# A change to a kernel

A Trainium2 kernel in raw Bass. Each change is traced through the code before it is run; then its result is given, and at the end why.

## The inputs

From the reference program:

~~~python
kernel_name = 'mk_vit_tower_d1_tok_img1024_r4_e19257'
~~~

The reference program's inputs, by name, type and shape:

~~~text
x: float32 [32, 3, 64, 64]
L0_tok_W: float32 [256, 768]
L0_tok_b: float32 [256]
L0_tok_pos_emb: float32 [16, 256]
L0_attn_W_kqv: float32 [256, 768]
L0_attn_b_kqv: float32 [768]
L0_attn_W_proj: float32 [256, 256]
L0_attn_b_proj: float32 [256]
L0_attn_slopes: float32 [16]
L0_ffn_fast_b: float32 [16, 16]
L0_ffn_w_fc: float32 [1024, 256]
L0_ffn_w_proj: float32 [256, 1024]
L0_ffn_u: float32 [1024, 16]
L0_ffn_v: float32 [16, 256]
L0_ffn_gate: float32 []
~~~

## The kernel

This version passes the check below. Parts that the changes do not touch are left out, as marked.

~~~python
from contextlib import ExitStack
import numpy as np
import concourse.bass as bass
from concourse import mybir
F32 = mybir.dt.float32
F32R = mybir.dt.float32r
BF16 = mybir.dt.bfloat16
ALU = mybir.AluOpType
ACT = mybir.ActivationFunctionType
AX = mybir.AxisListType
P = 128
IMAGES, CH, IMG, PATCH = 32, 3, 64, 16
SIDE = IMG // PATCH
S = SIDE * SIDE
TOK = IMAGES * S
FEAT = CH * PATCH * PATCH
E = 256
H, D = 16, 16
HID, RANK = 1024, 16
KF, KE, KH = FEAT // P, E // P, HID // P
HALVES = 2
HT = TOK // HALVES
BH = HT // P
BLOCKS = TOK // P
IPB = P // S
HPG = P // D
GRP = H // HPG
PAIR = 32
# ... lines 29 to 43 left out
C_GATE = C_SLOPE + H
# ... lines 45 to 48 left out
def build_program(nc, head, pos, tail, consts, w_q, w_k, w_v, w_fc, w_mlp, w_proj, proj_bias, u_t0, v_t0,
                  out_t):
    with ExitStack() as ctx:
        def sb(name, shape, dt=F32):
            return ctx.enter_context(nc.sbuf_tensor(name, shape, dt))
        def sem(name):
            return ctx.enter_context(nc.semaphore(name))
        psum = ctx.enter_context(nc.psum_tensor("psum", [P, 8, 512], F32))
# ... lines 57 to 71 stand in the diff
        rel = const_sb[:, C_REL:C_REL + S]
        neg = const_sb[:, C_NEG:C_NEG + S]
        img_mask = const_sb[:, C_IMG:C_IMG + 2]
        slope = const_sb[:, C_SLOPE:C_SLOPE + H]
        gate = const_sb[:, C_GATE:C_GATE + 1]
# ... lines 77 to 82 stand in the diff
        ident_bf = sb("ident_bf", [P, P], BF16)
        ident_r = sb("ident_r", [P, P], F32R)
        alibi = sb("alibi", [P, H, S])
        alibi_hi = sb("alibi_hi", [P, H, S], F32R)
        alibi_lo = sb("alibi_lo", [P, H, S], F32R)
        kqv_hi = sb("kqv_hi", [P, 3, KE, E], F32R)
        kqv_lo = sb("kqv_lo", [P, 3, KE, E], F32R)
        v_fold = sb("v_fold", [P, KE, 4, 2, RANK], F32R)
        fc_sum = sb("fc_sum", [P, KH])
        mlp_sum = sb("mlp_sum", [P, KE])
        fc_scale = sb("fc_scale", [P, 4, KH])
        mlp_scale = sb("mlp_scale", [P, 3, KE])
        fc_over = sb("fc_over", [P, KH, E], BF16)
        fc_under = sb("fc_under", [P, KH, E], BF16)
        mlp_over = sb("mlp_over", [P, KE, HID], BF16)
# ... lines 98 to 104 stand in the diff
        h1 = sb("h1", [P, BLOCKS, E])
        h2 = h1
        bn6 = sb("bn6", [P, 2, BLOCKS, 6])
        mv = sb("mv", [P, 2, BLOCKS, 2])
        std = sb("std", [P, 2, BLOCKS])
        rstd = sb("rstd", [P, 2, BLOCKS])
        z = sb("z", [P, BLOCKS, E])
        zt_hi = [sb(f"zt_hi{f}", [P, KE, HT], F32R) for f in range(HALVES)]
# ... lines 113 to 129 left out
        RING, PART_RING = 4, 3
# ... lines 131 to 138 left out
        tok_ps = [bank[b][:, 0:E] for b in range(BLOCKS)]
        zt_ps = [bank[4], bank[5]]
        q_ps = [bank[6], bank[3]]
# ... lines 142 to 148 stand in the diff
        ut_ps = [bank[4], bank[5]]
        mlpt_ps = [psum[:, i:i + 2, :] for i in (2, 6)]
        z2t_ps = [bank[2], bank[3]]
        h2t_ps = [bank[3], bank[6]]
        low_ps = [bank[1][:, 0:HT], bank[4][:, 0:HT]]
        FCB = [bank[i] for i in (0, 2, 1, 0, 5, 1, 2, 0)]
        mlp_ps = [[bank[7][:, m * HT:(m + 1) * HT] for m in range(KE)],
                  [bank[3][:, 0:HT], bank[6][:, 0:HT]]]
        head_in = [sem(f"head_in{i}") for i in range(KF)]
        pos_in = sem("pos_in")
        tail_in = [sem(f"tail_in{i}") for i in range(BH)]
        const_in = sem("const_in")
# ... lines 161 to 195 stand in the diff
        rstd1 = sem("rstd1")
        z1_ready = sem("z1_ready")
        residual_ready = sem("residual_ready")
        zt_turned = sem("zt_turned")
        zt_hi_ready = sem("zt_hi_ready")
# ... lines 201 to 205 left out
        k_copied = sem("k_copied")
# ... lines 207 to 221 left out
        o_done = sem("o_done")
        h2_ready = sem("h2_ready")
        bn2 = sem("bn2")
        var2 = sem("var2")
        std2 = sem("std2")
        rstd2 = sem("rstd2")
        z2_ready = sem("z2_ready")
# ... lines 229 to 243 left out
        out_ready = sem("out_ready")
        block = ctx.enter_context(nc.Block())
        WARM_PRODUCTS = 14
# ... lines 247 to 265 stand in the diff
                sp.dma_start(fc_sb[:, half, :], w_fc[:, half, :]).then_inc(fc_in[i], 16)
# ... lines 267 to 273 stand in the diff
                    sp.wait_ge(out_ready, f * KE + m + 1)
                    sp.dma_start(out_t[m * P:(m + 1) * P, f * HT:(f + 1) * HT],
                                 out_sb[:, f, m, :]).then_inc(out_done, 16)
            sp.wait_ge(out_done, 16 * HALVES * KE)
        @block.tensor
        def _(pe):
# ... lines 280 to 287 stand in the diff
                    for k in range(KE):
                        mm = pe.transpose(dst[:, k * HT + b * P:k * HT + (b + 1) * P],
                                          src[:, f * BH + b, k * P:(k + 1) * P], ident)
                mm.then_inc(signal, 1)
            def qkv(f, which, ps, w_hi, w_lo, signal):
                pe.wait_ge(w_hi, 1)
                pe.wait_ge(w_lo, 1)
                pe.wait_ge(zt_hi_ready, f + 1)
                pe.wait_ge(zt_lo_ready, f + 1)
                for g in range(GRP):
                    c = slice(g * P, (g + 1) * P)
                    for k in range(KE):
                        hi, lo = kqv_hi[:, which, k, c], kqv_lo[:, which, k, c]
                        for i, (w, part) in enumerate(((hi, zt_hi), (hi, zt_lo), (lo, zt_hi))):
                            mm = pe.matmul(ps[f][:, g * HT:(g + 1) * HT], w, part[f][:, k, :],
# ... lines 303 to 308 left out
            def value(f):
                pe.wait_ge(v_w_hi, 1)
                pe.wait_ge(v_w_lo, 1)
                pe.wait_ge(zt_hi_ready, f + 1)
                pe.wait_ge(zt_lo_ready, f + 1)
                for b in range(BH):
                    t = slice(b * P, (b + 1) * P)
                    for k in range(KE):
                        hi, lo = kqv_hi[:, V, k, :], kqv_lo[:, V, k, :]
                        for i, (part, w) in enumerate(((zt_hi, hi), (zt_hi, lo), (zt_lo, hi))):
                            mm = pe.matmul(v_ps[f][:, b * E:(b + 1) * E], part[f][:, k, t], w,
                                           start=k == 0 and i == 0, stop=k == KE - 1 and i == 2)
                mm.then_inc(v_done, 1)
# ... lines 322 to 329 left out
            def scores(f):
# ... lines 331 to 334 left out
                for b in range(BH):
                    for g in range(GRP):
                        c = (b * GRP + g) * QUAD * S
                        for j in range(PPB):
                            n = b * PPB + j
                            for i in range(2):
                                for r in range(2):
                                    rows = slice(r * 64, (r + 1) * 64)
                                    mm = pe.matmul(
# ... lines 344 to 348 left out
            def values(f):
                pe.wait_ge(v_copied, f + 1)
                for b in range(BH):
                    pe.wait_ge(pt_ready, f * BH + b + 1)
                    for g in range(GRP):
                        for i in range(QUAD):
# ... lines 355 to 357 left out
                            for j in range(PPB):
                                keys = slice(j * PAIR, (j + 1) * PAIR)
                                mm = pe.matmul(y_ps[f][i * PAIR:(i + 1) * PAIR, j, c:c + 2 * PAIR],
# ... lines 361 to 363 left out
                mm.then_inc(y_done, 1)
            def project(f):
                pe.wait_ge(proj_in, 16)
                pe.wait_ge(yt_ready, f + 1)
                for b in range(BH):
                    for g in range(GRP):
# ... lines 370 to 381 stand in the diff
                    for m in range(4):
                        mm = pe.transpose(ut_ps[i][:, m * P:(m + 1) * P],
                                          u_fold[:, 4 * i + m, :, :, :, :].bitcast(F32), ident)
                    mm.then_inc(ut_turned, 1)
# ... lines 386 to 395 stand in the diff
                            mm = pe.matmul(fct_ps[i][:, k, m * P:(m + 1) * P], part[:, 4 * i + m, k * P:(k + 1) * P],
# ... lines 397 to 403 stand in the diff
                    for o in range(KE):
                        c = (m % 2 * KE + o) * P
                        for n, part in enumerate((mlp_over, mlp_under)):
                            mm = pe.matmul(mlpt_ps[i][:, m // 2, c:c + P], part[:, o, h], ident_bf[:, :],
                                           start=n == 0, stop=n == 1)
                mm.then_inc(mlpt_turned, 1)
            def low_rank(f):
                pe.wait_ge(fold_step, 3)
                pe.wait_ge(z2t_hi_ready, f + 1)
                pe.wait_ge(z2t_lo_ready, f + 1)
                for k in range(KE):
                    for i, part in enumerate((z2t_hi, z2t_lo)):
                        mm = pe.matmul(low_ps[f], v_fold[:, k, :, :, :], part[f][:, k, :],
                                       start=k == 0 and i == 0, stop=k == KE - 1 and i == 1)
                mm.then_inc(low_done, 1)
            def hidden_main(f, j):
                n = f * STEPS + j
                pe.wait_ge(fct_ready, j // 2 + 1)
                for a in range(2):
                    m = 2 * j + a
                    for k in range(KE):
                        for i, part in enumerate((z2t_hi, z2t_lo)):
                            pe.matmul(FCB[n][:, a * HT:(a + 1) * HT], fc_t[:, k, m * P:(m + 1) * P],
                                      part[f][:, k, :], start=a == 0 and k == 0 and i == 0, stop=False,
                                      skip_group_check=True)
            def hidden_low(f, j):
                pe.wait_ge(ut_ready, 2)
                pe.wait_ge(low_ready, f + 1)
                n = f * STEPS + j
                for a in range(2):
                    m = 2 * j + a
                    mm = pe.matmul(FCB[n][:, a * HT:(a + 1) * HT], u_t[:, m * P:(m + 1) * P],
                                   low_t[:, f, :], start=False, stop=True, skip_group_check=True)
                mm.then_inc(fc_done, 1)
            def hidden(f, j):
                hidden_main(f, j)
                hidden_low(f, j)
            def mlp_out(f, j):
# ... lines 442 to 450 left out
                for a, m in order:
                    w = mlp_t[:, 2 * j + a, m * P:(m + 1) * P]
                    for i, part in enumerate((sq_hi, sq_lo)):
                        mm = pe.matmul(mlp_ps[f][m], w, part[:, n % RING, a, :],
                                       start=j == 0 and a == 0 and i == 0 and (m == 0 or f == 1),
                                       stop=last and a == 1 and i == 1, skip_group_check=True)
                    if last and a == 1 and m == 0:
                        mm.then_inc(mlp_tile, 1)
                mm.then_inc(mlp_step, 1)
            pe.wait_ge(warm_set, 1)
            for _ in range(WARM_PRODUCTS):
                pe.matmul(bank[7][:, 0:HT], warm[:, 0:P], warm[:, :], start=True, stop=True)
            for k in range(LAST):
# ... lines 464 to 472 stand in the diff
                    mm = embed(k, b)
# ... lines 474 to 509 stand in the diff
            pe.wait_ge(q_copied, 2)
# ... lines 511 to 517 stand in the diff
            pe.wait_ge(duo_ready, 3)
            turn_fc(1)
# ... lines 520 to 534 left out
            hidden(0, 2)
            pe.wait_ge(h2t_ready, 1)
            turn(1, z, z2t_ps[1], z2_ready, z2t_turned)
            pe.wait_ge(relu_ready, 2)
            hidden(0, 3)
            pe.wait_ge(mlpt_ready, 2)
# ... lines 541 to 548 stand in the diff
            hidden(1, 2)
            pe.wait_ge(relu_ready, 8)
            hidden(1, 3)
# ... lines 552 to 558 left out
        def _(act):
            act.wait_ge(eps_set, 1)
            nc.scalar.activation(table_junk[:, :], eps_sb[:, :], ACT.Sqrt)
            def norm_std(b, which, var_ready, std_ready):
                act.wait_ge(var_ready, b + 1)
                nc.scalar.activation(std[:, which, b:b + 1], mv[:, which, b, 1:2], ACT.Sqrt,
                                     bias=eps_sb[:, 0:1]).then_inc(std_ready, 1)
            def weight_high(which, arrived, ready):
                act.wait_ge(arrived, 16)
                nc.scalar.activation(kqv_hi[:, which, :, :], kqv_sb[:, which, :, :], ACT.Copy).then_inc(ready, 1)
            def copy_out(dst, src, turned, count, ready):
                act.wait_ge(turned, count)
                nc.scalar.activation(dst, src, ACT.Copy).then_inc(ready, 1)
            def fc_overs(tiles):
                act.wait_ge(fc_scaled, 3)
# ... lines 574 to 590 stand in the diff
            def mlp_signs(i):
                act.wait_ge(mlpt_turned, i + 1)
                nc.scalar.activation(mlp_t[:, 4 * i:4 * i + 4, :].rearrange("p (a b) e -> p a (b e)", a=2), mlpt_ps[i],
                                     ACT.Sign).then_inc(mlpt_ready, 1)
            def query_copy(f):
# ... lines 596 to 598 left out
                for g in range(GRP):
                    src = q_ps[f][:, g * HT:(g + 1) * HT].rearrange("p (n i s) -> p n i s", i=2, s=S)
# ... lines 601 to 609 left out
            def key_spread(f, heads):
                act.wait_ge(k_copied, f + 1)
                src = k_sb[:, f, :, :].rearrange("p g (n s) -> p (g n) s", s=S)
                for h in heads:
                    last = nc.scalar.activation(k_spread[:, f, :, h, :], src, ACT.Copy, scale=quad_mask[:, h:h + 1])
                last.then_inc(k_spread_act, 1)
            def exponentials(f):
                act.wait_ge(shift_ready, f + 1)
                nc.scalar.activation(prob[:, f, :, :], shifted[:, f, :, :], ACT.Exp,
                                     scale=float(D) ** -0.5).then_inc(prob_ready, 1)
            def value_copy(f):
                act.wait_ge(v_done, f + 1)
                nc.scalar.activation(v_sb2[:, f, :, :], v_ps[f].rearrange("p (b e) -> p b e", b=BH),
                                     ACT.Copy).then_inc(v_copied, 1)
            def duo_rows(f):
# ... lines 625 to 627 left out
                src = y_ps[f].rearrange("p j (g b h q) -> p g j b h q", g=GRP, h=2, q=PAIR)
                dst = y_duo[:, :, :, :, :, :].rearrange("p h g b j q -> p h g j b q")
                for g in range(GRP):
                    nc.scalar.activation(dst[:, 0, g], src[:, g, :, :, 0, :], ACT.Identity, scale=duo_mask[:, 0:1],
                                         bias=v_bias[:, g:g + 1]).then_inc(duo_ready, 1)
# ... lines 633 to 641 stand in the diff
            weight_high(Q, q_in, q_w_hi)
# ... lines 643 to 674 stand in the diff
            mlp_signs(0)
            copy_out(z2t_hi[0][:, :, :], z2t_ps[0][:, :], z2t_turned, 1, z2t_hi_ready)
            duo_rows(1)
            def low_high(f):
                act.wait_ge(low_done, f + 1)
                nc.scalar.activation(low_t[:, f, :], low_ps[f], ACT.Copy).then_inc(low_hi_ready, 1)
# ... lines 681 to 709 left out
        def _(dve):
            dve.memset(warm[:, :], 0.0).then_inc(warm_set, 1)
            dve.memset(eps_sb[:, :], EPS).then_inc(eps_set, 1)
            def fc_sums(i):
                tiles = slice(i * KH // 2, (i + 1) * KH // 2)
                dve.wait_ge(fc_in[i], 16)
                dve.tensor_reduce(fc_sum[:, tiles], fc_sb[:, tiles, :], AX.X, ALU.add,
                                  apply_absolute_value=True).then_inc(fc_summed, 1)
            def scales(sums, scale, n, length, summed, scaled):
                dve.wait_ge(summed, n)
                dve.tensor_scalar(scale[:, 0, :], sums[:, :], 1.0 / length, EPS, ALU.mult,
                                  ALU.max).then_inc(scaled, 1)
                dve.wait_ge(scaled, 1)
                dve.tensor_scalar(scale[:, 1, :], scale[:, 0, :], 0.5, None, ALU.mult).then_inc(scaled, 1)
                dve.tensor_scalar(scale[:, 2, :], scale[:, 0, :], -0.5, None, ALU.mult).then_inc(scaled, 1)
            def fc_overs(tiles):
                dve.wait_ge(fc_scaled, 3)
# ... lines 727 to 755 stand in the diff
            def zt_low(f):
                low_part(zt_lo[f][:, :, :], zt_ps[f][:, :].rearrange("p (k t) -> p k t", k=KE), zt_hi[f][:, :, :],
                         f + 1, zt_hi_ready, zt_lo_ready)
# ... lines 759 to 761 left out
            def key_copy(f):
                dve.wait_ge(k_done, f + 1)
                dve.tensor_tensor(k_sb[:, f, :, :], k_ps[f].rearrange("p (g t) -> p g t", g=GRP),
                                  k_bias.rearrange("p (g o) -> p g o", o=1).broadcast_to([P, GRP, HT]),
                                  ALU.add).then_inc(k_copied, 1)
            def key_spread(f, heads):
                dve.wait_ge(k_copied, f + 1)
                src = k_sb[:, f, :, :].rearrange("p g (n s) -> p (g n) s", s=S)
                for h in heads:
                    last = dve.tensor_scalar(k_spread[:, f, :, h, :], src, quad_mask[:, h:h + 1], None, ALU.mult)
                last.then_inc(k_spread_dve, 1)
            def per_row(t, f):
                return t[:, f, :].rearrange("p (n o) -> p n o", o=1).broadcast_to([P, SCORES, S])
            def softmax_shift(f):
# ... lines 776 to 780 left out
                dve.tensor_tensor(shifted[:, f, :, :].rearrange("p (r n) s -> p r n s", r=2), rows_,
                                  max_.broadcast_to([P, 2, SCORES // 2, S]), ALU.subtract).then_inc(shift_ready, 1)
            def softmax_sum(f):
                dve.wait_ge(prob_ready, f + 1)
                dve.tensor_reduce(ssum[:, f, :], prob[:, f, :, :], AX.X, ALU.add).then_inc(sum_ready, 1)
                dve.wait_ge(sum_ready, f + 1)
                dve.reciprocal(srec[:, f, :], ssum[:, f, :]).then_inc(recip_ready, 1)
            def softmax_divide(f):
                dve.wait_ge(recip_ready, f + 1)
                if f > 0:
                    dve.wait_ge(pt_ready, BH * f)
# ... lines 792 to 797 stand in the diff
                    dve.transpose(prob_t[:, f, :, b, :, :], src[:, :, b, :, :]).then_inc(pt_ready, 1)
            def rows_sum(f):
                dve.wait_ge(duo_ready, 3 * f + 3)
                even, odd = (y_duo[:, h, :, :, :, :].rearrange("p g b j q -> p (g b j q)") for h in range(2))
# ... lines 802 to 813 stand in the diff
                rows = slice(FOLD // 2, FOLD)
                dve.tensor_tensor(low_t[rows, f, :], low_ps[f][rows, :], low_t[rows, f, :].bitcast(F32),
                                  ALU.subtract).then_inc(low_ready, 1)
# ... lines 817 to 824 left out
            def square(n):
# ... lines 826 to 829 left out
                dve.tensor_tensor(sq[:, r, :, :], relu[:, r, :, :], relu[:, r, :, :], ALU.mult).then_inc(sq_ready, 1)
# ... lines 831 to 834 left out
                low_part(sq_lo[:, n % RING, :, :], sq[:, n % PART_RING, :, :], sq_hi[:, n % RING, :, :], n + 1,
                         sq_hi_ready, sq_lo_ready)
# ... lines 837 to 868 stand in the diff
            normalise2(1)
            z2t_low(0)
# ... lines 871 to 884 left out
                for m in range(KE):
                    result(f, m)
# ... lines 887 to 892 stand in the diff
                pool.tensor_scalar(ident_r[:, :], ident, 1.0, 1.0, ALU.mult, ALU.mult).then_inc(identr_done, 1)
                pool.tensor_scalar(ident_bf[:, :], ident, 1.0, 1.0, ALU.mult, ALU.mult).then_inc(identbf_done, 1)
                pool.tensor_tensor(alibi[:, :, :], rel_, slope.rearrange("p (h o) -> p h o", o=1).broadcast_to(
                    [P, H, S]), ALU.mult).then_inc(alibi_step, 1)
                pool.wait_ge(alibi_step, 1)
                pool.tensor_tensor(alibi[:, :, :], alibi[:, :, :], neg_, ALU.add).then_inc(alibi_step, 1)
            def bias_parts():
                pool.wait_ge(alibi_step, 2)
                pool.tensor_scalar(alibi_hi[:, :, :], alibi[:, :, :], 1.0, 1.0, ALU.mult,
                                   ALU.mult).then_inc(alibi_step, 1)
                pool.wait_ge(alibi_step, 3)
                pool.tensor_tensor(alibi_lo[:, :, :], alibi[:, :, :], alibi_hi[:, :, :].bitcast(F32),
                                   ALU.subtract).then_inc(alibi_step, 1)
            def weight_low(which, hi_ready, signal):
# ... lines 907 to 919 stand in the diff
            def key_spread(f, heads):
                pool.wait_ge(k_copied, f + 1)
                src = k_sb[:, f, :, :].rearrange("p g (n s) -> p (g n) s", s=S)
                for h in heads:
                    last = pool.tensor_scalar(k_spread[:, f, :, h, :], src, quad_mask[:, h:h + 1], 1.0,
                                              ALU.mult, ALU.mult)
                last.then_inc(k_spread_pool, 1)
            def square(n):
# ... lines 928 to 931 left out
                pool.tensor_tensor(sq[:, r, :, :], relu[:, r, :, :], relu[:, r, :, :],
                                   ALU.mult).then_inc(sq_pool, 1)
# ... lines 934 to 937 left out
                pool.tensor_tensor(sq_lo[:, n % RING, :, :], sq[:, r, :, :], sq_hi[:, n % RING, :, :].bitcast(F32),
                                   ALU.subtract).then_inc(sq_lo_pool, 1)
            def unders(w, scale, dst, tiles, scaled, signal):
                pool.wait_ge(scaled, 3)
# ... lines 942 to 953 stand in the diff
                                              ALU.mult, ALU.mult)
                last.then_inc(fold_step, 1)
            def hidden_factors():
                hi, lo = u_fold[:, :, 0, 0, 0, :], u_fold[:, :, 0, 1, 0, :]
                pool.wait_ge(u_step, 2)
                pool.tensor_scalar(hi, u_scaled[:, :, :], 1.0, 1.0, ALU.mult, ALU.mult).then_inc(u_step, 1)
                pool.wait_ge(u_step, 3)
                pool.tensor_tensor(lo, u_scaled[:, :, :], hi.bitcast(F32), ALU.subtract).then_inc(u_step, 1)
                pool.wait_ge(u_step, 4)
                pool.tensor_scalar(u_fold[:, :, 0, :, 1, :], u_fold[:, :, 0, :, 0, :].bitcast(F32), 1.0, 1.0,
                                   ALU.mult, ALU.mult).then_inc(u_step, 1)
                pool.wait_ge(u_step, 5)
                pool.tensor_scalar(u_fold[:, :, 1, :, :, :].rearrange("p m a b r -> p m (a b r)"),
                                   u_fold[:, :, 0, :, :, :].rearrange("p m a b r -> p m (a b r)").bitcast(F32),
                                   1.0, 1.0, ALU.mult, ALU.mult).then_inc(u_step, 1)
# ... lines 969 to 979 stand in the diff
def shape_constants():
    p = np.arange(P)
    key, query = np.arange(S)[None, :], (p % S)[:, None]
    seen = key <= query
    c = np.zeros((P, C_END), np.float32)
    c[:, C_ID:C_ID + P] = np.eye(P)
    c[:, C_DUO:C_DUO + 2] = p[:, None] // D % 2 == np.arange(2)[None, :]
    c[:, C_QUAD:C_QUAD + QUAD] = p[:, None] // D % QUAD == np.arange(QUAD)[None, :]
    c[:, C_IMG:C_IMG + 2] = p[:, None] // S % 2 == np.arange(2)[None, :]
# ... lines 989 to 997 stand in the diff
    import concourse.bacc as bacc
    from concourse.bass_utils import run_bass_kernel_spmd
    a = np.asarray
    def by_partition(w):
        return w.reshape(-1, P, w.shape[-1]).transpose(1, 0, 2)
    patches = a(x).reshape(IMAGES, CH, SIDE, PATCH, SIDE, PATCH).transpose(1, 3, 5, 0, 2, 4)
    x_t = by_partition(patches.reshape(FEAT, TOK))
    w_k, w_q, w_v = (by_partition(w) for w in np.split(a(L0_attn_W_kqv), 3, axis=1))
    b_k, b_q, b_v = (b.reshape(GRP, P) for b in np.split(a(L0_attn_b_kqv), 3))
# ... lines 1007 to 1009 left out
    consts[:, C_QB:C_KB] = b_q.T
    consts[:, C_KB:C_VB] = b_k.T
# ... lines 1012 to 1018 stand in the diff
        "w_fc": by_partition(a(L0_ffn_w_fc)),
# ... lines 1020 to 1027 stand in the diff
    args = {n: nc.dram_tensor(n, t.shape, mybir.dt.from_np(t.dtype), kind="ExternalInput").ap()
            for n, t in arrays.items()}
    out_t = nc.dram_tensor("out_t", (E, TOK), F32, kind="ExternalOutput").ap()
    build_program(nc, out_t=out_t, **args)
    got = run_bass_kernel_spmd(nc, [arrays], core_ids=[0])
    return a(got.results[0]["out_t"]).T.reshape(IMAGES, S, E)
~~~

## The check

Each version is built for the chip and then run in the instruction-level simulator with its race detector on. The run must end, and the outputs must be finite and agree with the reference within bounds. A version can fail by a data race, a semaphore race, a deadlock, NaN or inf, wrong values, a read of memory that it has not written, or a refusal by the build. The simulator fills memory that was never written with NaN and refuses most reads of bytes that still belong to an earlier tile.

## Change 1, to the kernel above

~~~diff
--- before.py
+++ after.py
@@ -57,15 +57,16 @@
         bank = [psum[:, i, :] for i in range(8)]
         head_sb = sb("head_sb", [P, KF, HT + E])
         tail_sb = sb("tail_sb", [P, BH, KF, P])
-        pos_sb = sb("pos_sb", [S + 1, P + E])
+        pos_sb = sb("pos_sb", [P, 2, E])
         const_sb = sb("const_sb", [P, C_END])
         kqv_sb = sb("kqv_sb", [P, 3, KE, E])
         proj_sb = sb("proj_sb", [P, KE, E])
         proj_bias_sb = sb("proj_bias_sb", [P, E])
         fc_sb = sb("fc_sb", [P, KH, E])
         mlp_sb = sb("mlp_sb", [P, KE, HID])
-        u_sb = sb("u_sb", [RANK, HID + RANK])
-        v_sb = sb("v_sb", [P, KE, RANK])
+        u_sb = sb("u_sb", [P, KH, RANK])
+        v_sb = sb("v_sb", [RANK, E + RANK])
+        vf_sb = sb("vf_sb", [P, KE, RANK])
         ident = const_sb[:, C_ID:C_ID + P]
         duo_mask = const_sb[:, C_DUO:C_DUO + 2]
         quad_mask = const_sb[:, C_QUAD:C_QUAD + QUAD]
@@ -77,6 +78,7 @@
         q_bias = const_sb[:, C_QB:C_QB + GRP]
         k_bias = const_sb[:, C_KB:C_KB + GRP]
         v_bias = const_sb[:, C_VB:C_END]
+        posb = pos_sb[:, 0, :]
         warm = sb("warm", [P, HT], BF16)
         table_junk = sb("table_junk", [P, 1])
         eps_sb = sb("eps_sb", [P, 1])
@@ -98,7 +100,6 @@
         mlp_under = sb("mlp_under", [P, KE, HID], BF16)
         fc_t = sb("fc_t", [P, KE, HID], F32R)
         mlp_t = sb("mlp_t", [P, KH, E], F32R)
-        uf_sb = sb("uf_sb", [P, KH, RANK])
         u_scaled = sb("u_scaled", [P, KH, RANK])
         u_fold = sb("u_fold", [P, KH, 2, 2, 2, RANK], F32R)
         u_t = sb("u_t", [FOLD, HID], F32R)
@@ -142,7 +143,7 @@
         k_ps = [bank[7], bank[7]]
         v_ps = [bank[0], bank[6]]
         s_ps = [psum[:, 1:3, 0:HT], psum[:, 4:6, 0:HT]]
-        uf_ps = bank[4][:, 0:KH * RANK]
+        vf_ps = bank[0][:, 0:KE * RANK]
         y_ps = [psum[:, 0:4, 0:HT], psum[:, 4:8, 0:HT]]
         o_ps = [bank[b][:, 0:E] for b in (0, 1, 4, 5)]
         fct_ps = [psum[:, i:i + 2, :] for i in (6, 2)]
@@ -161,35 +162,36 @@
         q_in, k_in, v_in = sem("q_in"), sem("k_in"), sem("v_in")
         fc_in = [sem(f"fc_in{i}") for i in range(2)]
         mlp_in = [sem(f"mlp_in{i}") for i in range(KE)]
-        small_in, v0_in = sem("small_in"), sem("v0_in")
+        u_in, v0_in = sem("u_in"), sem("v0_in")
         proj_in = sem("proj_in")
         proj_bias_in = sem("proj_bias_in")
         out_done = sem("out_done")
         warm_set = sem("warm_set")
         eps_set = sem("eps_set")
         q_zero = sem("q_zero")
-        h1_copied = sem("h1_copied")
+        posb_done = sem("posb_done")
         identr_done = sem("identr_done")
         identbf_done = sem("identbf_done")
         alibi_step = sem("alibi_step")
         q_w_hi, k_w_hi, v_w_hi = sem("q_w_hi"), sem("k_w_hi"), sem("v_w_hi")
         q_w_lo, k_w_lo, v_w_lo = sem("q_w_lo"), sem("k_w_lo"), sem("v_w_lo")
         fold_step = sem("fold_step")
-        fc_summed = sem("fc_summed")
+        fc_summed, fc_summed_act = sem("fc_summed"), sem("fc_summed_act")
         fc_scaled = sem("fc_scaled")
         mlp_summed = sem("mlp_summed")
         mlp_scaled = sem("mlp_scaled")
         fc_over_act, fc_over_dve, fc_under_pool = sem("fc_over_act"), sem("fc_over_dve"), sem("fc_under_pool")
-        mlp_over_act, mlp_under_pool = sem("mlp_over_act"), sem("mlp_under_pool")
+        mlp_over_pool, mlp_under_pool = sem("mlp_over_pool"), sem("mlp_under_pool")
         fct_turned = sem("fct_turned")
         fct_ready = sem("fct_ready")
         mlpt_turned = sem("mlpt_turned")
         mlpt_ready = sem("mlpt_ready")
-        uf_done, uf_copied = sem("uf_done"), sem("uf_copied")
+        vf_done, vf_copied = sem("vf_done"), sem("vf_copied")
         u_step = sem("u_step")
         ut_turned = sem("ut_turned")
         ut_ready = sem("ut_ready")
         tok_done = sem("tok_done")
+        h1_ready = sem("h1_ready")
         bn1 = sem("bn1")
         var1 = sem("var1")
         std1 = sem("std1")
@@ -247,19 +249,19 @@
         STEPS = KH // 2
         LAST = KF - 2
         Q, K, V = 0, 1, 2
-        FC_DVE = 4
+        FC_DVE = 2
         @block.sync
         def _(sp):
             for k in range(KF):
                 if k == LAST:
-                    sp.dma_start(pos_sb[:, :], pos).then_inc(pos_in, 16)
+                    sp.dma_start(pos_sb[:, :, :], pos).then_inc(pos_in, 16)
                 sp.dma_start(head_sb[:, k, :], head[:, k, :]).then_inc(head_in[k], 16)
             sp.dma_start(tail_sb[:, 0, :, :], tail[:, 0, :, :]).then_inc(tail_in[0], 16)
             sp.dma_start(const_sb[:, :], consts).then_inc(const_in, 16)
             sp.dma_start(tail_sb[:, 1, :, :], tail[:, 1, :, :]).then_inc(tail_in[1], 16)
             sp.dma_start(kqv_sb[:, K, :, :], w_k).then_inc(k_in, 16)
             sp.dma_start(kqv_sb[:, Q, :, :], w_q).then_inc(q_in, 16)
-            sp.dma_start(u_sb[:, :], u_t0).then_inc(small_in, 16)
+            sp.dma_start(v_sb[:, :], v_t0).then_inc(v0_in, 16)
             sp.dma_start(kqv_sb[:, V, :, :], w_v).then_inc(v_in, 16)
             for i in range(2):
                 half = slice(i * KH // 2, (i + 1) * KH // 2)
@@ -267,7 +269,7 @@
             sp.dma_start(proj_bias_sb[:, :], proj_bias.broadcast_to([P, E])).then_inc(proj_bias_in, 16)
             for o in range(KE):
                 sp.dma_start(mlp_sb[:, o, :], w_mlp[:, o, :]).then_inc(mlp_in[o], 16)
-            sp.dma_start(v_sb[:, :, :], v_t0).then_inc(v0_in, 16)
+            sp.dma_start(u_sb[:, :, :], u_t0).then_inc(u_in, 16)
             sp.dma_start(proj_sb[:, :, :], w_proj).then_inc(proj_in, 16)
             for f in range(HALVES):
                 for m in range(KE):
@@ -280,8 +282,6 @@
             def embed(k, b):
                 lhs = head_sb[:, k, b * P:(b + 1) * P] if b < BH else tail_sb[:, b - BH, k, :]
                 return pe.matmul(tok_ps[b], lhs, head_sb[:, k, HT:HT + E], start=k == 0, stop=k == KF - 1)
-            def positions(b):
-                return pe.matmul(tok_ps[b], pos_sb[:, 0:P], pos_sb[:, P:P + E], start=False, stop=False)
             def turn(f, src, dst, ready, signal):
                 for b in range(BH):
                     pe.wait_ge(ready, f * BH + b + 1)
@@ -370,12 +370,12 @@
                         mm = pe.matmul(o_ps[f * BH + b], yt[:, f, g, b * P:(b + 1) * P], proj_sb[:, g, :],
                                        start=g == 0, stop=g == GRP - 1)
                     mm.then_inc(o_done, 1)
-            def fold_u():
-                pe.wait_ge(small_in, 16)
-                for m in range(KH):
-                    mm = pe.matmul(uf_ps[:, m * RANK:(m + 1) * RANK], u_sb[:, m * P:(m + 1) * P], u_sb[:, HID:HID + RANK],
+            def fold_v():
+                pe.wait_ge(v0_in, 16)
+                for k in range(KE):
+                    mm = pe.matmul(vf_ps[:, k * RANK:(k + 1) * RANK], v_sb[:, k * P:(k + 1) * P], v_sb[:, E:E + RANK],
                                    start=True, stop=True)
-                mm.then_inc(uf_done, 1)
+                mm.then_inc(vf_done, 1)
             def turn_u():
                 pe.wait_ge(u_step, 6)
                 for i in range(2):
@@ -386,10 +386,8 @@
             def turn_fc(i):
                 pe.wait_ge(identbf_done, 1)
                 pe.wait_ge(fc_under_pool, KH // 2 * (i + 1))
-                if i == 0:
-                    pe.wait_ge(fc_over_dve, FC_DVE)
-                else:
-                    pe.wait_ge(fc_over_act, KH - FC_DVE)
+                pe.wait_ge(fc_over_dve, FC_DVE)
+                pe.wait_ge(fc_over_act, KH // 2 * (i + 1) - FC_DVE)
                 for k in range(KE):
                     for m in range(4):
                         for n, part in enumerate((fc_over, fc_under)):
@@ -397,7 +395,7 @@
                                            ident_bf[:, :], start=n == 0, stop=n == 1)
                 mm.then_inc(fct_turned, 1)
             def turn_mlp(i):
-                pe.wait_ge(mlp_over_act, KE)
+                pe.wait_ge(mlp_over_pool, KE)
                 pe.wait_ge(mlp_under_pool, KE)
                 for m in range(4):
                     h = slice((4 * i + m) * P, (4 * i + m + 1) * P)
@@ -464,9 +462,6 @@
                 pe.wait_ge(head_in[k], 16)
                 for b in range(BH):
                     embed(k, b)
-            pe.wait_ge(pos_in, 16)
-            for b in range(BH):
-                positions(b)
             for b in range(BH):
                 for k in range(LAST, KF):
                     pe.wait_ge(head_in[k], 16)
@@ -474,36 +469,27 @@
                 mm.then_inc(tok_done, 1)
             pe.wait_ge(tail_in[0], 16)
             for k in range(KF):
-                if k == 1:
-                    positions(2)
                 mm = embed(k, 2)
             mm.then_inc(tok_done, 1)
-            pe.wait_ge(tail_in[1], 16)
-            for k in range(1):
-                embed(k, 3)
             pe.wait_ge(const_in, 16)
             turn(0, z, zt_ps[0], z1_ready, zt_turned)
-            positions(3)
-            for k in range(1, 3):
-                embed(k, 3)
+            pe.wait_ge(tail_in[1], 16)
+            for k in range(KF):
+                mm = embed(k, 3)
+            mm.then_inc(tok_done, 1)
             key(0)
             query(0)
-            for k in range(3, KF):
-                mm = embed(k, 3)
-            mm.then_inc(tok_done, 1)
-            pe.wait_ge(h1_copied, 2)
+            fold_v()
+            turn(1, z, zt_ps[1], z1_ready, zt_turned)
+            pe.wait_ge(vf_copied, 1)
+            value(0)
             score_bias(0)
             scores(0)
-            turn(1, z, zt_ps[1], z1_ready, zt_turned)
-            value(0)
-            fold_u()
             pe.wait_ge(k_copied, 1)
             key(1)
-            pe.wait_ge(h1_copied, 3)
             query(1)
             pe.wait_ge(q_copied, 1)
             value(1)
-            pe.wait_ge(uf_copied, 1)
             score_bias(1)
             scores(1)
             pe.wait_ge(shift_ready, 1)
@@ -511,7 +497,6 @@
             pe.wait_ge(v_copied, 1)
             values(0)
             pe.wait_ge(v_copied, 2)
-            pe.wait_ge(k_copied, 2)
             turn_fc(0)
             pe.wait_ge(shift_ready, 2)
             turn_u()
@@ -541,8 +526,9 @@
             turn(1, h2, h2t_ps[1], h2_ready, h2t_turned)
             mlp_out(0, 0)
             low_rank(1)
-            hidden(1, 0)
+            hidden_main(1, 0)
             mlp_out(0, 1)
+            hidden_low(1, 0)
             pe.wait_ge(relu_ready, 6)
             hidden(1, 1)
             mlp_out(0, 2)
@@ -574,17 +560,19 @@
                 for m in tiles:
                     nc.scalar.activation(fc_over[:, m, :], fc_sb[:, m, :], ACT.Relu,
                                          bias=fc_scale[:, 2, m:m + 1]).then_inc(fc_over_act, 1)
+            def fc_sums(tiles):
+                act.wait_ge(fc_in[1], 16)
+                for m in tiles:
+                    if m > tiles[0]:
+                        act.wait_ge(fc_summed_act, m - tiles[0])
+                    nc.scalar.activation(mlp_under[:, 0, 0:E], fc_sb[:, m, :], ACT.Abs,
+                                         accum_out=fc_sum[:, m:m + 1]).then_inc(fc_summed_act, 1)
             def mlp_sums(o):
                 act.wait_ge(mlp_in[o], 16)
                 if o > 0:
                     act.wait_ge(mlp_summed, o)
                 nc.scalar.activation(mlp_over[:, 0, :], mlp_sb[:, o, :], ACT.Abs,
                                      accum_out=mlp_sum[:, o:o + 1]).then_inc(mlp_summed, 1)
-            def mlp_overs(o):
-                act.wait_ge(mlp_scaled, 3)
-                act.wait_ge(mlp_summed, KE)
-                nc.scalar.activation(mlp_over[:, o, :], mlp_sb[:, o, :], ACT.Relu,
-                                     bias=mlp_scale[:, 2, o:o + 1]).then_inc(mlp_over_act, 1)
             def fc_signs(i):
                 act.wait_ge(fct_turned, i + 1)
                 nc.scalar.activation(fc_t[:, :, i * 512:(i + 1) * 512], fct_ps[i], ACT.Sign).then_inc(fct_ready, 1)
@@ -633,9 +621,6 @@
                 src = y_ps[f].rearrange("p j (c h q) -> p j c h q", h=2, q=PAIR)
                 dst = y_duo[:, 1, :, :, :, :].rearrange("p g b j q -> p j (g b) q")
                 nc.scalar.activation(dst, src[:, :, :, 1, :], ACT.Copy, scale=duo_mask[:, 1:2]).then_inc(duo_ready, 1)
-            def rows_copy(b, n):
-                act.wait_ge(z1_ready, b + n)
-                nc.scalar.activation(h1[:, b:b + n, :], psum[:, b:b + n, 0:E], ACT.Copy).then_inc(h1_copied, 1)
             norm_std(0, 0, var1, std1)
             norm_std(1, 0, var1, std1)
             weight_high(K, k_in, k_w_hi)
@@ -643,32 +628,28 @@
             copy_out(zt_hi[0][:, :, :], zt_ps[0][:, :], zt_turned, 1, zt_hi_ready)
             norm_std(2, 0, var1, std1)
             weight_high(V, v_in, v_w_hi)
-            rows_copy(0, 2)
-            rows_copy(2, 1)
+            norm_std(3, 0, var1, std1)
             key_spread(0, (0,))
             query_copy(0)
-            norm_std(3, 0, var1, std1)
+            copy_out(vf_sb[:, :, :], vf_ps.rearrange("p (k r) -> p k r", r=RANK), vf_done, 1, vf_copied)
+            copy_out(zt_hi[1][:, :, :], zt_ps[1][:, :], zt_turned, 2, zt_hi_ready)
+            fc_sums(range(KH // 2, KH))
+            value_copy(0)
             nc.scalar.activation(table_junk[:, :], eps_sb[:, :], ACT.Exp)
+            exponentials(0)
             mlp_sums(0)
-            copy_out(zt_hi[1][:, :, :], zt_ps[1][:, :], zt_turned, 2, zt_hi_ready)
-            exponentials(0)
-            value_copy(0)
-            rows_copy(3, 1)
-            copy_out(uf_sb[:, :, :], uf_ps.rearrange("p (m r) -> p m r", r=RANK), uf_done, 1, uf_copied)
             mlp_sums(1)
             key_copy(1)
-            key_spread(1, (0, 1))
+            key_spread(1, (0,))
             query_copy(1)
             value_copy(1)
             fc_overs(range(FC_DVE, KH))
             exponentials(1)
-            mlp_overs(0)
             duo_rows(0)
             fc_signs(0)
             for i in range(2):
                 copy_out(u_t[:, i * 512:(i + 1) * 512], ut_ps[i], ut_turned, i + 1, ut_ready)
             fc_signs(1)
-            mlp_overs(1)
             nc.scalar.activation(table_junk[:, :], eps_sb[:, :], ACT.Sqrt)
             norm_std(0, 1, var2, std2)
             norm_std(1, 1, var2, std2)
@@ -727,29 +708,28 @@
                 for m in tiles:
                     dve.tensor_scalar(fc_over[:, m, :], fc_sb[:, m, :], fc_scale[:, 1, m:m + 1],
                                       fc_scale[:, 2, m:m + 1], ALU.max, ALU.add).then_inc(fc_over_dve, 1)
-            def moments(b, which, src, bn_sem, var_sem):
-                dve.bn_stats(bn6[:, which, b, :], src).then_inc(bn_sem, 1)
+            def stats(b, which, hidden_state, src, other, src_done, h_sem, bn_sem, var_sem):
+                dve.wait_ge(src_done, b + 1)
+                dve.tensor_tensor(hidden_state[:, b, :], src, other, ALU.add).then_inc(h_sem, 1)
+                dve.wait_ge(h_sem, b + 1)
+                dve.bn_stats(bn6[:, which, b, :], hidden_state[:, b, :]).then_inc(bn_sem, 1)
                 dve.wait_ge(bn_sem, b + 1)
                 dve.bn_aggr(mv[:, which, b, :], bn6[:, which, b, :]).then_inc(var_sem, 1)
-            def normalise(b, which, src, std_sem, rstd_sem, z_sem):
+            def normalise(b, which, hidden_state, std_sem, rstd_sem, z_sem):
                 dve.wait_ge(std_sem, b + 1)
                 dve.reciprocal(rstd[:, which, b:b + 1], std[:, which, b:b + 1]).then_inc(rstd_sem, 1)
                 dve.wait_ge(rstd_sem, b + 1)
-                dve.tensor_scalar(z[:, b, :], src, mv[:, which, b, 0:1], rstd[:, which, b:b + 1],
+                dve.tensor_scalar(z[:, b, :], hidden_state[:, b, :], mv[:, which, b, 0:1], rstd[:, which, b:b + 1],
                                   ALU.subtract, ALU.mult).then_inc(z_sem, 1)
             def stats1(b):
-                dve.wait_ge(tok_done, b + 1)
-                moments(b, 0, tok_ps[b], bn1, var1)
+                stats(b, 0, h1, tok_ps[b], posb, tok_done, h1_ready, bn1, var1)
             def normalise1(b):
-                normalise(b, 0, tok_ps[b], std1, rstd1, z1_ready)
+                normalise(b, 0, h1, std1, rstd1, z1_ready)
             def stats2(b):
                 dve.wait_ge(residual_ready, b // BH + 1)
-                dve.wait_ge(o_done, b + 1)
-                dve.tensor_tensor(h2[:, b, :], o_ps[b], h1[:, b, :], ALU.add).then_inc(h2_ready, 1)
-                dve.wait_ge(h2_ready, b + 1)
-                moments(b, 1, h2[:, b, :], bn2, var2)
+                stats(b, 1, h2, o_ps[b], h1[:, b, :], o_done, h2_ready, bn2, var2)
             def normalise2(b):
-                normalise(b, 1, h2[:, b, :], std2, rstd2, z2_ready)
+                normalise(b, 1, h2, std2, rstd2, z2_ready)
             def low_part(dst, src, hi, count, hi_ready, signal):
                 dve.wait_ge(hi_ready, count)
                 dve.tensor_tensor(dst, src, hi.bitcast(F32), ALU.subtract).then_inc(signal, 1)
@@ -792,6 +772,7 @@
                 for i in range(2):
                     dve.scalar_tensor_tensor(prob_n[:, :, i, :], prob[:, f, :, :], img_mask[:, i:i + 1],
                                              per_row(srec, f), ALU.mult, ALU.mult).then_inc(norm_ready, 1)
+            def softmax_turn(f):
                 dve.wait_ge(norm_ready, 2 * f + 2)
                 src = prob_n[:, :, :, :].rearrange("p (r b h) i s -> p r b h (i s)", r=2, b=BH)
                 for b in range(BH):
@@ -802,12 +783,12 @@
                 dve.tensor_tensor(yt[:, f, :, :].rearrange("p g t -> p (g t)"), even, odd,
                                   ALU.add).then_inc(yt_ready, 1)
             def low_rank_factors():
-                dve.wait_ge(uf_copied, 1)
+                dve.wait_ge(u_in, 16)
                 dve.wait_ge(fc_scaled, 1)
                 dve.reciprocal(fc_scale[:, 3, :], fc_scale[:, 0, :]).then_inc(u_step, 1)
                 dve.wait_ge(u_step, 1)
                 recip = fc_scale[:, 3, :].rearrange("p (m o) -> p m o", o=1).broadcast_to([P, KH, RANK])
-                dve.scalar_tensor_tensor(u_scaled[:, :, :], uf_sb[:, :, :], gate, recip,
+                dve.scalar_tensor_tensor(u_scaled[:, :, :], u_sb[:, :, :], gate, recip,
                                          ALU.mult, ALU.mult).then_inc(u_step, 1)
             def low_low(f):
                 dve.wait_ge(low_hi_ready, f + 1)
@@ -837,32 +818,35 @@
             def tokens_copy(f):
                 dve.wait_ge(h2t_turned, f + 1)
                 dve.tensor_copy(h2_t[:, f, :, :], h2t_ps[f].rearrange("p (k t) -> p k t", k=KE)).then_inc(h2t_ready, 1)
+            dve.wait_ge(posb_done, 1)
             stats1(0)
             stats1(1)
             normalise1(0)
             normalise1(1)
+            zt_low(0)
             stats1(2)
-            zt_low(0)
             normalise1(2)
             fc_sums(0)
+            stats1(3)
             key_copy(0)
+            normalise1(3)
             key_spread(0, (2, 3))
-            fc_sums(1)
-            stats1(3)
-            scales(fc_sum, fc_scale, 2, E, fc_summed, fc_scaled)
-            normalise1(3)
+            zt_low(1)
             softmax_shift(0)
-            zt_low(1)
+            dve.wait_ge(fc_summed_act, KH // 2)
+            scales(fc_sum, fc_scale, 1, E, fc_summed, fc_scaled)
+            low_rank_factors()
             softmax_sum(0)
             softmax_divide(0)
+            softmax_turn(0)
             scales(mlp_sum, mlp_scale, KE, HID, mlp_summed, mlp_scaled)
             key_spread(1, (3,))
             fc_overs(range(FC_DVE))
-            low_rank_factors()
             softmax_shift(1)
             softmax_sum(1)
+            softmax_divide(1)
             rows_sum(0)
-            softmax_divide(1)
+            softmax_turn(1)
             stats2(0)
             stats2(1)
             normalise2(0)
@@ -887,6 +871,8 @@
         @block.gpsimd
         def _(pool):
             pool.memset(q_pad[:, :, :, :, :], 0.0).then_inc(q_zero, 1)
+            pool.wait_ge(pos_in, 16)
+            pool.tensor_tensor(posb, pos_sb[:, 0, :], pos_sb[:, 1, :], ALU.add).then_inc(posb_done, 1)
             def bias_tables():
                 pool.wait_ge(const_in, 16)
                 rel_, neg_ = (t.rearrange("p (o s) -> p o s", o=1).broadcast_to([P, H, S]) for t in (rel, neg))
@@ -907,13 +893,13 @@
                 pool.wait_ge(hi_ready, 1)
                 pool.tensor_tensor(kqv_lo[:, which, :, :], kqv_sb[:, which, :, :],
                                    kqv_hi[:, which, :, :].bitcast(F32), ALU.subtract).then_inc(signal, 1)
-            bias_tables()
             weight_low(K, k_w_hi, k_w_lo)
             weight_low(Q, q_w_hi, q_w_lo)
+            bias_tables()
             bias_parts()
             def residual(f):
                 pool.wait_ge(proj_bias_in, 16)
-                pool.wait_ge(h1_copied, 1 if f == 0 else 3)
+                pool.wait_ge(z1_ready, BH * (f + 1))
                 rows_ = h1[:, f * BH:(f + 1) * BH, :]
                 pool.tensor_tensor(rows_, rows_, proj_bias_sb[:, :].rearrange("p (o e) -> p o e", o=1).broadcast_to(
                     [P, BH, E]), ALU.add).then_inc(residual_ready, 1)
@@ -942,12 +928,17 @@
                 for m in tiles:
                     pool.tensor_scalar(dst[:, m, :], w[:, m, :], scale[:, 2, m:m + 1], scale[:, 1, m:m + 1],
                                        ALU.min, ALU.add).then_inc(signal, 1)
+            def mlp_overs():
+                pool.wait_ge(mlp_scaled, 3)
+                for o in range(KE):
+                    pool.tensor_scalar(mlp_over[:, o, :], mlp_sb[:, o, :], mlp_scale[:, 1, o:o + 1],
+                                       mlp_scale[:, 2, o:o + 1], ALU.max, ALU.add).then_inc(mlp_over_pool, 1)
             def value_factors():
-                pool.wait_ge(v0_in, 16)
+                pool.wait_ge(vf_copied, 1)
                 hi, lo = v_fold[:, :, 0, 0, :], v_fold[:, :, 0, 1, :]
-                pool.tensor_scalar(hi, v_sb[:, :, :], 1.0, 1.0, ALU.mult, ALU.mult).then_inc(fold_step, 1)
+                pool.tensor_scalar(hi, vf_sb[:, :, :], 1.0, 1.0, ALU.mult, ALU.mult).then_inc(fold_step, 1)
                 pool.wait_ge(fold_step, 1)
-                pool.tensor_tensor(lo, v_sb[:, :, :], hi.bitcast(F32), ALU.subtract).then_inc(fold_step, 1)
+                pool.tensor_tensor(lo, vf_sb[:, :, :], hi.bitcast(F32), ALU.subtract).then_inc(fold_step, 1)
                 pool.wait_ge(fold_step, 2)
                 for i in range(1, 4):
                     last = pool.tensor_scalar(v_fold[:, :, i, :, :], v_fold[:, :, 0, :, :].bitcast(F32), 1.0, 1.0,
@@ -969,11 +960,12 @@
             key_spread(0, (1,))
             weight_low(V, v_w_hi, v_w_lo)
             unders(fc_sb, fc_scale, fc_under, range(KH), fc_scaled, fc_under_pool)
-            key_spread(1, (2,))
+            value_factors()
+            key_spread(1, (1, 2))
             unders(mlp_sb, mlp_scale, mlp_under, range(KE), mlp_scaled, mlp_under_pool)
             hidden_factors()
             residual(0)
-            value_factors()
+            mlp_overs()
             residual(1)
             for n in range(STEPS):
                 square(n)
@@ -989,9 +981,6 @@
     c[:, C_REL:C_REL + S] = D ** 0.5 * np.where(seen, key - query, 0)
     c[:, C_NEG:C_NEG + S] = np.where(seen, 0.0, D ** 0.5 * NEG_INF)
     return c
-def position_rows():
-    s = np.arange(S + 1)[:, None]
-    return ((s == np.arange(P)[None, :] % S) | (s == S)).astype(np.float32)
 def kernel(x, L0_tok_W, L0_tok_b, L0_tok_pos_emb, L0_attn_W_kqv, L0_attn_b_kqv, L0_attn_W_proj,
            L0_attn_b_proj, L0_attn_slopes, L0_ffn_fast_b, L0_ffn_w_fc, L0_ffn_w_proj, L0_ffn_u,
            L0_ffn_v, L0_ffn_gate):
@@ -1012,7 +1001,7 @@
     consts[:, C_VB:C_END] = b_v.T
     arrays = {
         "head": np.concatenate([x_t[:, :, 0:HT], by_partition(a(L0_tok_W).T)], axis=2),
-        "pos": np.concatenate([position_rows(), np.vstack([a(L0_tok_pos_emb), a(L0_tok_b)])], axis=1),
+        "pos": np.stack([np.tile(a(L0_tok_pos_emb), (IPB, 1)), np.tile(a(L0_tok_b), (P, 1))], axis=1),
         "tail": x_t[:, :, HT:TOK].reshape(P, KF, BH, P).transpose(0, 2, 1, 3),
         "consts": consts,
         "w_q": w_q, "w_k": w_k, "w_v": w_v,
@@ -1020,8 +1009,8 @@
         "w_mlp": by_partition(a(L0_ffn_w_proj)),
         "w_proj": by_partition(a(L0_attn_W_proj)),
         "proj_bias": a(L0_attn_b_proj).reshape(1, E),
-        "u_t0": np.concatenate([a(L0_ffn_u).T, a(L0_ffn_fast_b)], axis=1),
-        "v_t0": by_partition(a(L0_ffn_v).T),
+        "u_t0": by_partition(a(L0_ffn_u)),
+        "v_t0": np.concatenate([a(L0_ffn_v), a(L0_ffn_fast_b).T], axis=1),
     }
     arrays = {n: np.ascontiguousarray(t) for n, t in arrays.items()}
     nc = bacc.Bacc("TRN2", target_bir_lowering=False, num_devices=1)
~~~

### Trace

1. The diff, hunk by hunk.
 - Buffers: pos_sb becomes [P,2,E]; u_sb [P,KH,RANK]; v_sb [RANK,E+RANK]; vf_sb is new; uf_sb is gone; posb = pos_sb[:,0,:].
 - PSUM: uf_ps (bank 4) becomes vf_ps, bank 0, columns 0 to 31.
 - Semaphores: u_in, posb_done, fc_summed_act, mlp_over_pool, vf_done, vf_copied, h1_ready. FC_DVE goes from 4 to 2.
 - PE: the positions matmuls go, embed(·,3) moves after turn(0), fold_v comes before turn(1), value(0) before scores(0), and `pe.wait_ge(k_copied, 2)` before turn_fc(0) goes. turn_fc and turn_mlp waits change. hidden(1,0) is split.
 - ACT: fc_sums added; rows_copy and mlp_overs removed; order changed.
 - DVE: stats writes h1; softmax_turn split off. Pool: posb add, mlp_overs, value_factors earlier.
 - Host: pos, u_t0, v_t0.

2. Position path. `pool.wait_ge(pos_in, 16)` precedes an in-place add of equal access patterns, and DVE waits posb_done 1 once. Host pos is [128,2,256]: 16 rows tiled IPB=8 times gives 128, and bias is tiled 128 times. Token row p has position p%16, the patch order being (image, side, side). Values agree.

3. Embed start flags. k==0 starts and k==KF-1 stops. KF=6, LAST=4. Bank b is used alone for tok_ps[b]. Bank 3 is also q_ps[1] and bank 0 is v_ps[0] and vf_ps; these need ordering.

4. PE waits after embedding. turn(0) waits z1_ready 1 and 2. DVE: stats1(0), stats1(1), normalise1(0), normalise1(1), zt_low(0), stats1(2). zt_low(0) waits zt_hi_ready 1 from ACT, which needs zt_turned 1, posted by turn(0). Turn(0) needs only z1_ready 2. No cycle. Embed(·,3) then runs, tok_done 4.

5. fold_v writes bank 0 columns 0:32 after v0_in. Does a reader of tok_ps[0] remain? stats1(0) reads tok_ps[0] by tensor_tensor, bn_stats reads h1, and normalise reads h1. Turn(0) waited z1_ready 2, which follows the add through h1_ready, so bank 0 and bank 1 are free. tok_ps[1] was read before z1_ready 2 too. The wait closes this.

6. value(0) writes bank 0 (v_ps[0], 512 columns) after vf_copied 1, which ends the ACT read of vf_ps. Closed. Scores(0) and score_bias(0) write psum[:,1:3], banks 1 and 2. Bank 2 held tok_ps[2], read by stats1(2). turn(1) waits z1_ready 3 and 4, before scores(0). Closed. Bank 3: tok_ps[3] read by stats1(3), z1_ready 4; query(1) comes later. Closed.

7. Bank 5, zt_ps[1]: turn(1) writes it; ACT copies, DVE zt_low(1) reads. scores(1) writes banks 4 and 5. Bank 4 (zt_ps[0]) was read by zt_low(0). qkv key(0) waited zt_lo_ready 1. value(1) waits zt_hi_ready 2 and zt_lo_ready 2 before scores(1). Closed.

8. Bank 7: key(0), then key(1) after the wait for k_copied 1. key_copy(0) is DVE; ACT key_copy(1) reads k_ps[1]. The next writer of bank 7 is turn_fc(0), fct_ps[0] = banks 6:8. The wait `k_copied, 2` is removed. Which waits now cover it? turn_fc(0) waits fc_under_pool 4, fc_over_dve 2, fc_over_act 2. ACT order: key_copy(1), key_spread(1,(0,)), query_copy(1), value_copy(1), fc_overs. fc_over_act 2 follows key_copy(1) on ACT, and key_spread(1) waits k_copied 2, which is the completion of key_copy(1), before fc_overs. Also `v_copied, 2`. DVE key_spread(1,(3,)) waits k_copied 2 before fc_overs. Both give a transitive semaphore order. If key_copy(1) on ACT were to signal k_copied, this closes; key_spread(1) requires it. Bank 6: q_ps[0] and v_ps[1]; value(1) comes after q_copied 1, turn_fc(0) after v_copied 2.

9. y_ps[0] = banks 0 to 3, values(0). v_ps[0] read by value_copy(0): v_copied 1. Banks 1,2 are scores(0): `shift_ready, 1`, kept. Bank 3, q_ps[1]: the q_copied 2 wait stays printed in the kernel. PE order around it unchanged.

10. turn_fc counts. Call 0: tiles 0..3; over_dve 2 gives tiles 0,1, over_act 2 gives 2,3. Call 1: act 4*2-2=6 gives tiles 2..7. fc_overs(range(2,8)) increments 6. Formulas: DVE max(w, s/2)+(-s/2) = relu(w - s/2); ACT Relu(w+bias -s/2). Equal. mlp_overs on Pool has the same form as DVE, with mlp_scale[1]=+0.5. Correct.

11. fc sums. DVE fc_sums(0): tiles 0..3. ACT fc_sums(range(4,8)): waits fc_in[1]; writes junk in mlp_under[:,0,0:E], accumulates fc_sum[:,4..7]. m=5 waits 1, m=6 waits 2, m=7 waits 3. Then DVE waits fc_summed_act 4 and scales waits fc_summed 1. Does a reader race with the junk? mlp_under is written by Pool unders after mlp_scaled 3, after scales on mlp_summed, after mlp_sums on ACT which follows fc_sums; and fc_scaled 3 follows fc_summed_act 4, which Pool's fc unders waited for. Ordered. Junk is bf16 while accumulation is fp32; the mlp_sums code has the same form.

12. mlp_over junk by mlp_sums, row 0: mlp_sums(1) waits mlp_summed 1. Pool mlp_overs waits mlp_scaled 3, which follows mlp_summed 2. Both complete. It reads mlp_sb; mlp_in was waited on by ACT for both tiles and reaches Pool through the chain.

13. scales: scaled waits 1, then values 2,3. low_rank_factors directly after: waits u_in 16, fc_scaled 1, reads fc_scale[:,0]. Does its u_step count stay 2? Yes, hidden_factors waits 2. u_in DMA is queued late, after mlp; does it hang? DMA has no wait before it. `gate` from const_sb: does DVE know const_in? The z1_ready chain does not; key_spread(0) on DVE reads quad_mask, a const_sb slice, also with k_copied. k_done came from PE after const_in. DVE waited k_done 1 in key_copy(0). Closed.

14. Algebra of the fold. Old: u@? with lhsT=u.T [16,1024], rhs=fast_b: u·B. v_sb = v.T. New: vf = lhsT v [16, E] transposed times fast_b.T, giving (v.T B.T)=(B v).T. u B v is the same. u_fold from u_sb [P,KH,16] by_partition(u) with [1024,16]: same layout. v_sb is fp32 in both operands. vf_ps in two starts of disjoint columns in bank 0: the second start clears bits only, each group being a single matmul. Fine.

15. value_factors on Pool waits vf_copied 1. It sits before key_spread(1,(1,2)). k_spread heads: (0,) ACT, (3,) DVE, (1,2) Pool. In f=0: (0,), (2,3), (1,). All four covered. Semaphores k_spread_* count f+1 each. fine.

16. Residual: h1 += proj_bias in place by Pool. Readers of h1 before: bn_stats and normalise1. `z1_ready, BH*(f+1)` gives 2 and 4, after normalise of those blocks. bn_stats finished before var→std. stats2 waits residual_ready. h2 is h1: DVE writes in place, turn reads h2. h2_ready count: o_done b+1, h2_ready b+1. PE turn h2 waits h2_ready. Fine.

17. Cycles. ACT queue: norm_std(0),(1), weight_high K, Q, copy_out zt_hi0 (needs turn(0)), norm_std(2) needs var1 3 (DVE stats1(2) after zt_low(0)). weight_high V, norm_std(3) needs stats1(3), after fc_sums(0), which needs fc_in[0] only; tok_done 4 needs tail_in[1]. key_spread(0) needs key_copy(0), after stats1(3), needing PE key(0), which needs k_w_lo from Pool. query_copy(0), vf copy, zt_hi1: turn(1) needs z1_ready 4; normalise1(3) follows key_copy(0); PE key(0) precedes. No cycle. query(0) into bank 6. Value(0) needs v_w_lo on Pool: after key_spread(0,(1,)), which needs k_copied 1. Fine. DVE zt_low(1) then softmax_shift(0) needs scores(0), needing k_spreads and q_copied 1, alibi. ACT fc_sums, value_copy(0), exponentials. DVE fc scales need ACT fc_sums, before exponentials(0). No cycle. DVE scales mlp need mlp_sums(0,1), after exponentials(0). ok. softmax_sum(0) needs prob_ready. key_spread(1) needs ACT key_copy(1), needing k_done 2: PE key(1) after scores(0). Fine. DVE fc_overs, softmax_shift(1): scores(1) need Pool key_spread(1), after unders fc (fc_scaled 3) and value_factors. Fine.

18. softmax_divide(1) now precedes rows_sum(0). It waits pt_ready 2, softmax_turn(0) done. prob_n reused after the turns. rows_sum(0) needs duo_ready 3 (ACT duo_rows(0), after exponentials(1)), PE values(0), no need of pt 4. PE values(0) precedes turn_fc(0), fine. o_done via project(0) needs yt_ready 1.

19. turn_u uses ut_ps banks 4,5 after shift_ready 2, u_step 6 from Pool hidden_factors, which follows mlp unders. o_ps banks 0, 1, 4, 5 are in left-out parts. turn_mlp waits mlp_over_pool 2: Pool after residual(0) (z1_ready 2, proj_bias_in). Fine. mlpt_ps[0] banks 2,3.

20. low_rank(0) waits fold_step 3: the increments are 1, 1, 1 = 3. hidden_main(1,0) writes FCB[4] = bank 5 and hidden_low(1,0) waits low_ready 2. mlp_out(0,1) touches only bank 7 between. DVE low_low(1) needs low_done 2, already issued. mlp_out(0,1) waits square parts of step 1. FCB[4] group open while bank 7 accumulates: different banks. Does bank 5 have earlier readers? o_ps[3] read by stats2(3), z2_ready 4 waited in turn(1, z). Closed.

21. bn_stats now reads SBUF. h1's add takes one PSUM input and one SBUF. Legal. SBUF growth: pos 2048 against (384*4=1536) = +512; u_sb 512 against 4160; v_sb 1088 against 128; vf_sb 128; uf_sb −512. Net falls.

22. The race detector and const_in on ACT: quad_mask in key_spread is covered by k_copied. norm_std uses eps only. On Pool, bias_tables now follows weight_low, with its own const_in wait; ident_r and alibi waits remain before score_bias.

23. mlp_under junk: Pool unders for mlp writes row 0 after mlp_scaled 3. PE warm bank 7 is unaffected, with key(0) in the same queue. The riskiest access is turn_fc(0) into bank 7 without the k_copied wait, and fc_over_act 2, v_copied 2 and key_spread(1) close it. Forecast: the version is expected to run clean with right values.

Verdict before the run: it passes the check (chance of passing: 80 in 100).

### Result

The version passed the check.

## Why change 1 passed

A near version failed with a data race:

~~~text
PsumBankConflict: PSUM bank conflict (core 0): PE WRITE(psum) and the earlier DVE READ(psum) both use PSUM bank 2, partitions 0-31, and nothing orders them: the earlier instruction is DVE instruction #14 and engine PE is only synchronized with DVE instructions through #13.
Prior Instruction I-1049 : DVE TensorTensor wait:S[tok_done]>=3 out=[dt.float32@h1_set+512:[[1024, 128], [1, 256]]] in=[dt.float32@psum_set+1024:[[4096, 128], [1, 256]], dt.float32@pos_sb_set:[[512, 128], [1, 256]]] op=AluOpType.add  update:S[h1_ready]++1
[cut]
~~~

From that version to this one:

~~~diff
--- before.py
+++ after.py
@@ -475,17 +475,15 @@
             turn(0, z, zt_ps[0], z1_ready, zt_turned)
             pe.wait_ge(tail_in[1], 16)
-            for k in range(3):
-                embed(k, 3)
+            for k in range(KF):
+                mm = embed(k, 3)
+            mm.then_inc(tok_done, 1)
             key(0)
             query(0)
             fold_v()
-            for k in range(3, KF):
-                mm = embed(k, 3)
-            mm.then_inc(tok_done, 1)
-            score_bias(0)
-            scores(0)
             turn(1, z, zt_ps[1], z1_ready, zt_turned)
             pe.wait_ge(vf_copied, 1)
             value(0)
+            score_bias(0)
+            scores(0)
             pe.wait_ge(k_copied, 1)
             key(1)
@@ -631,14 +629,14 @@
             norm_std(2, 0, var1, std1)
             weight_high(V, v_in, v_w_hi)
-            fc_sums(range(KH // 2, KH))
+            norm_std(3, 0, var1, std1)
             key_spread(0, (0,))
             query_copy(0)
             copy_out(vf_sb[:, :, :], vf_ps.rearrange("p (k r) -> p k r", r=RANK), vf_done, 1, vf_copied)
+            copy_out(zt_hi[1][:, :, :], zt_ps[1][:, :], zt_turned, 2, zt_hi_ready)
+            fc_sums(range(KH // 2, KH))
+            value_copy(0)
+            nc.scalar.activation(table_junk[:, :], eps_sb[:, :], ACT.Exp)
+            exponentials(0)
             mlp_sums(0)
-            norm_std(3, 0, var1, std1)
-            nc.scalar.activation(table_junk[:, :], eps_sb[:, :], ACT.Exp)
-            copy_out(zt_hi[1][:, :, :], zt_ps[1][:, :], zt_turned, 2, zt_hi_ready)
-            exponentials(0)
-            value_copy(0)
             mlp_sums(1)
             key_copy(1)
@@ -830,13 +828,13 @@
             normalise1(2)
             fc_sums(0)
+            stats1(3)
             key_copy(0)
+            normalise1(3)
             key_spread(0, (2, 3))
-            stats1(3)
-            normalise1(3)
+            zt_low(1)
+            softmax_shift(0)
             dve.wait_ge(fc_summed_act, KH // 2)
             scales(fc_sum, fc_scale, 1, E, fc_summed, fc_scaled)
             low_rank_factors()
-            softmax_shift(0)
-            zt_low(1)
             softmax_sum(0)
             softmax_divide(0)
~~~

The change removes PE's `pe.wait_ge(h1_copied, 2)`. In the passing kernel before it, that wait held back `score_bias(0)` and `scores(0)`: their target `s_ps[0]` is `psum[:, 1:3, 0:HT]`, and bank 2 also holds `tok_ps[2]`.

`stats1(2)` now reads `tok_ps[2]` once, in its add into `h1`; `bn_stats` and `normalise1(2)` read SBUF. The cover is `turn(1, z, zt_ps[1], z1_ready, zt_turned)`, issued before `score_bias(0)`. Its `pe.wait_ge(ready, f * BH + b + 1)` waits for `z1_ready` 3, then 4, and `normalise1(2)` gives the third increment only after that add.

The near version issues `score_bias(0)` and `scores(0)` before `turn(1, ...)`. PE's latest knowledge of DVE there is `zt_lo_ready` 1, from `key(0)`. Counting two memsets, six instructions of `stats1(0)` and `stats1(1)`, four of the two normalisations and one `zt_low(0)` gives 13, so the add of `stats1(2)` is #14. That matches "only synchronized with DVE instructions through #13" and `tok_done` >= 3. The PE write is not named; likely it is the first matmul of `score_bias(0)` that reaches bank 2.

The rule comes from the message and from the Trainium skill's page on PSUM: two engines must be kept apart by bank and quadrant.

On a chip. No chip run of this version is shown, and a pass in the simulator leaves that open.

The trace in hindsight. The forecast was right. Step 6 decided it: `turn(1)` waits for `z1_ready` 3 and 4 before `scores(0)`, and the near version's message confirms the hazard that this closes.

Step 19 is false in "o_ps banks 0, 1, 4, 5 are in left-out parts": the line `o_ps = [bank[b][:, 0:E] for b in (0, 1, 4, 5)]` and the matmul of `project` that writes it are printed; only the calls of `project` are left out.

Step 8 rests partly on left-out lines for what ACT's `key_copy(1)` signals, and step 20 on the left-out waits of `mlp_out`. Step 23 ranked bank 7 as riskiest; the run passes there, and the near version broke at bank 2. The pass also settles the cycles of step 17 and the bank 6 and 7 reuse under the checker.

To carry over. When a change removes a PE wait and reorders matmuls over reused PSUM banks, find for each bank its last reader on another engine, and check that a wait already passed in PE's order covers that reader's count.
